# A change to a kernel

A Trainium2 kernel in Tile for eight cores. Each change is traced through the code before it is run; then its result is given, and at the end why.

## The inputs

From the reference program:

~~~python
kernel_name = 'mk_xattn_ffn_d1_seqx_r4_ccf8cf'
~~~

The reference program's inputs, by name, type and shape, before any split over the cores:

~~~text
x: bfloat16 [4, 512, 512]
ctx_1024: bfloat16 [4, 512, 256]
L0_xattn_in_proj_w: bfloat16 [512, 256]
L0_xattn_conv_w: bfloat16 [512, 4]
L0_xattn_conv_b: bfloat16 [512]
L0_xattn_x_proj_w: bfloat16 [48, 512]
L0_xattn_dt_proj_w: bfloat16 [512, 16]
L0_xattn_dt_proj_b: bfloat16 [512]
L0_xattn_A_log: bfloat16 [512, 16]
L0_xattn_D: bfloat16 [512]
L0_ffn_w_gate: bfloat16 [2048, 512]
L0_ffn_w_up: bfloat16 [2048, 512]
L0_ffn_w_down: bfloat16 [512, 2048]
~~~

## The kernel

This version passes the check below.

~~~python
import concourse.bass as bass
from concourse import mybir
F32 = mybir.dt.float32
BF = mybir.dt.bfloat16
AF = mybir.ActivationFunctionType
ALU = mybir.AluOpType
PSUM = bass.MemoryType.PSUM
P = 128
L = 512
NS = 16
CH = 128
NCH = L // CH
SEG = CH + 2
HN = 8
CHUNKS = [(0, 128), (128, 128), (256, 128), (384, 64), (448, 64)]
NK = len(CHUNKS)
LAST = NK - 1
LAT = 180
TICK = 3413.3
T0 = 8408
FILL_FROM = 36000
PATIENCE = 0
GATE_OFF = -10
SAME = 100
START = {"ACT": 18120, "DVE": 17600, "POOL": 12000, "PE": 15300, "SP": 15000, "DMA": 23840}
W_PRIO = [5, 15, 25]
BC_AT = {2: -20, 3: -20}
EXP_OFF = -25
HC_ENG = {(15, 0): "DVE", (15, 1): "DVE"}
BM_POOL = {1: -12, 4: -12, 8: -12}
GT_ENG = {2: "DVE", 3: "DVE", 4: "DVE"}
FPRIO = [60, 100, 130, 145, 160]
RS_BOOST = 20
class Task:
    def __init__(self, eng, dur, fn, deps, prio, lat, dma, ring, tmin, nolat, seq):
        self.eng, self.dur, self.fn, self.deps, self.prio = eng, dur, fn, deps, prio
        self.lat, self.dma, self.ring, self.tmin, self.nolat, self.seq = lat, dma, ring, tmin, nolat, seq
        self.start = self.done = None
class Ring:
    def __init__(self, n):
        self.n, self.order, self.readers = n, [], {}
    def release(self, task, readers):
        self.readers[task] = readers
    def ready(self):
        if len(self.order) < self.n:
            return 0
        readers = self.readers[self.order[-self.n]]
        if any(r.start is None for r in readers):
            return None
        return max(r.done for r in readers)
class Sched:
    def __init__(self, filler=None):
        self.left, self.n, self.filler, self.cols = [], 0, filler, {}
    def pe_time(self, at, cols, count=True):
        while cols > 0:
            k = int((at + T0) // TICK)
            busy = self.cols.get(k - 1, 0) >= 3060
            rate = 1 / 0.833 if not busy else 1.95 if self.cols.get(k - 2, 0) >= 3060 else 2.4
            room = (k + 1) * TICK - T0 - at
            n = min(cols, max(room * rate, 1))
            if count:
                self.cols[k] = self.cols.get(k, 0) + n
            at += n / rate
            cols -= n
        return int(at) + 1
    def fill(self, at):
        if self.filler is None or at < FILL_FROM:
            return
        while at - self.free["PE"] > 350:
            self.filler()
            self.free["PE"] = self.pe_time(self.free["PE"], 128)
    def ring(self, n):
        return Ring(n)
    def add(self, eng, dur, fn, deps, prio, lat=None, dma=None, ring=None, tmin=0, nolat=()):
        self.n += 1
        t = Task(eng, dur, fn, list(deps), prio, LAT if lat is None else lat, dma, ring, tmin, list(nolat), self.n)
        self.left.append(t)
        return t
    def ready(self, t):
        r = t.tmin
        for d in t.deps:
            if d.start is None:
                return None
            r = max(r, d.done + (0 if d in t.nolat else SAME if d.eng == t.eng and not d.dma else d.lat))
        if t.ring is not None:
            k = t.ring.ready()
            if k is None:
                return None
            r = max(r, k)
        return r
    def run(self):
        free = self.free = dict(START)
        log = []
        while self.left:
            first, cand = {}, []
            for t in self.left:
                r = self.ready(t)
                if r is not None:
                    at = max(r, free[t.eng])
                    cand.append((at, t))
                    first[t.eng] = min(first.get(t.eng, at), at)
            pick = {}
            for at, t in cand:
                if at <= first[t.eng] + PATIENCE:
                    key = (t.prio, at, t.seq)
                    if t.eng not in pick or key < pick[t.eng][0]:
                        pick[t.eng] = (key, at, t)
            _, t = min((at, t.seq) for _, at, t in pick.values())
            at, t = next((at, x) for _, at, x in pick.values() if x.seq == t)
            t.start = at
            if t.eng == "PE":
                self.fill(at)
                t.dur = self.pe_time(at, t.dur / 0.833) - at
            free[t.eng] = at + t.dur
            t.done = at + t.dur
            if t.dma:
                free["DMA"] = max(free["DMA"], t.done) + t.dma
                t.done = free["DMA"]
            if t.ring is not None:
                t.ring.order.append(t)
            self.left.remove(t)
            log.append(t)
            t.fn()
        self.log = log
        return max(t.done for t in log)
EPS = 1e-5
GROUPS = [list(range(8))]
def input_shard_spec():
    bat = ("core_a", "core_b")
    all8 = ("core_a", "core_b", "hbm")
    return {
        "x": (bat, None, None),
        "ctx_1024": (bat, None, None),
        "L0_xattn_dt_proj_w": ("hbm", None),
        "L0_xattn_dt_proj_b": ("hbm",),
        "L0_xattn_A_log": ("hbm", None),
        "L0_xattn_D": ("hbm",),
        "L0_ffn_w_gate": (all8, None),
        "L0_ffn_w_up": (all8, None),
        "L0_ffn_w_down": (None, all8),
    }
def kernel(tc, ins, outs):
    nc = tc.nc
    V, S, G, T, SP = nc.vector, nc.scalar, nc.gpsimd, nc.tensor, nc.sync
    out = outs[0]
    from contextlib import ExitStack
    with ExitStack() as es:
        sb = es.enter_context(tc.tile_pool(name="sb", bufs=1))
        w1 = es.enter_context(tc.tile_pool(name="w1", bufs=2))
        pp = es.enter_context(tc.tile_pool(name="pp", bufs=2, space=PSUM))
        py = es.enter_context(tc.tile_pool(name="py", bufs=2, space=PSUM))
        pf = es.enter_context(tc.tile_pool(name="pf", bufs=1, space=PSUM))
        es.enter_context(tc.manual_schedule())
        pr_es = ExitStack()
        pr = pr_es.enter_context(tc.tile_pool(name="pr", bufs=1))
        def t(shape, dt, name):
            return sb.tile(shape, dt, name=name)
        def tp(shape, dt, name):
            return pr.tile(shape, dt, name=name)
        def flat(x):
            return x[:].rearrange("p a b -> p (a b)")
        wgT = t([P, 8, 4 * 256], BF, "wgT")
        wuT = t([P, 8, 4 * 256], BF, "wuT")
        wdT = t([P, 8, 2 * 512], BF, "wdT")
        wgs = t([P, 4, 256], BF, "wgs")
        wus = t([P, 4, 256], BF, "wus")
        wds = t([P, 2, 512], BF, "wds")
        xsend = [t([P, 8, ln // 4], BF, f"xsend{c}") for c, (_, ln) in enumerate(CHUNKS)]
        xrecv = [t([P, 8, ln // 4], BF, f"xrecv{c}") for c, (_, ln) in enumerate(CHUNKS)]
        oshape = [[P, 256]] * 3 + [[64, 256], [32, 512]]
        osend = [t(sh, BF, f"osend{c}") for c, sh in enumerate(oshape)]
        orecv = [t([sh[0], 8, sh[1]], BF, f"orecv{c}") for c, sh in enumerate(oshape)]
        shared = [wgT[:], wuT[:], wdT[:]] + [a[:] for a in xrecv] + [a[:] for a in orecv]
        ctx_sb = tp([P, 4, 256], BF, "ctx_sb")
        W_sb = tp([P, 4, 256], BF, "W_sb")
        cw_sb = tp([P, 4, 4], BF, "cw_sb")
        cb_sb = tp([P, 4], BF, "cb_sb")
        xp_sb = tp([P, 512], BF, "xp_sb")
        dtw_sb = tp([P, 2, P], BF, "dtw_sb")
        al_sb = tp([P, 2, NS], BF, "al_sb")
        dtb_sb = tp([P, 2], BF, "dtb_sb")
        D_sb = t([P, 2], BF, "D_sb")
        xz = tp([P, 2, L], BF, "xz")
        xc = t([P, 4, 256], BF, "xc")
        wg_sb = tp([P, 2, 512], BF, "wg_sb")
        wu_sb = t([P, 2, 512], BF, "wu_sb")
        wd_sb = t([P, 4, 256], BF, "wd_sb")
        ctx_src = ins["ctx_1024"][0].rearrange("(lb p) d -> p lb d", p=P)
        ones = t([P, P], BF, "ones")
        onesd = t([P, P], BF, "onesd")
        ident = t([P, P], BF, "ident")
        V.memset(ones[:], 1.0)
        G.affine_select(
            out=ident[:], in_=ones[:], compare_op=ALU.is_equal, fill=0.0, base=0,
            pattern=[[-1, P]], channel_multiplier=1,
        )
        G.memset(xp_sb[:], 0.0)
        G.memset(dtw_sb[:], 0.0)
        S.preload_act_table_set("exp_and_others")
        SP.dma_start(out=W_sb[:], in_=ins["L0_xattn_in_proj_w"][:, :].rearrange("(et p) d -> p et d", p=P))
        SP.dma_start(out=cw_sb[:], in_=ins["L0_xattn_conv_w"][:, :].rearrange("(et p) k -> p et k", p=P))
        SP.dma_start(out=ctx_sb[:], in_=ctx_src)
        SP.dma_start(out=al_sb[:], in_=ins["L0_xattn_A_log"][:, :].rearrange("(et p) n -> p et n", p=P))
        SP.dma_start(out=wg_sb[:], in_=ins["L0_ffn_w_gate"][:, :].rearrange("(hb p) d -> p hb d", p=P))
        SP.dma_start(out=xp_sb[0:48, :], in_=ins["L0_xattn_x_proj_w"][:, :])
        SP.dma_start(out=cb_sb[:], in_=ins["L0_xattn_conv_b"][:].rearrange("(et p) -> p et", p=P))
        SP.dma_start(out=dtw_sb[:, :, 0:16], in_=ins["L0_xattn_dt_proj_w"][:, :].rearrange("(et p) r -> p et r", p=P))
        SP.dma_start(out=dtb_sb[:], in_=ins["L0_xattn_dt_proj_b"][:].rearrange("(et p) -> p et", p=P))
        hs = SP.snap(SP.partition_id() % 2)
        SP.dma_start(
            out=xz[:], in_=ins["x"][0][bass.ds(hs * 256, 256), :].rearrange("(et p) l -> p et l", p=P)
        )
        hv = V.snap(V.partition_id() % 2)
        SP.dma_start(out=wu_sb[:], in_=ins["L0_ffn_w_up"][:, :].rearrange("(hb p) d -> p hb d", p=P))
        SP.dma_start(out=wd_sb[:], in_=ins["L0_ffn_w_down"][:, :].rearrange("(db p) h -> p db h", p=P))
        SP.dma_start(out=D_sb[:], in_=ins["L0_xattn_D"][:].rearrange("(et p) -> p et", p=P))
        SP.dma_start(
            out=xc[:], in_=ins["x"][0][:, bass.ds(hs * 256, 256)].rearrange("(lb p) e -> p lb e", p=P)
        )
        nsem = 3 + 2 * NK
        cc = es.enter_context(tc.collective(replica_groups=GROUPS, shared_outs=shared, sems=nsem))
        sems = list(cc.sems)
        def bcast(dst, src, sem, **kw):
            inc = cc.remote_dma_broadcast_einops(dst, src, remote_sem=sem, **kw)
            cc.wait_inc(sem, inc, acquire=[dst])
        V.memset(onesd[:], 1.0 / 512.0)
        epst = t([P, 1], F32, "epst")
        V.memset(epst[:], EPS)
        nonesd = t([P, P], BF, "nonesd")
        V.memset(nonesd[:], -1.0 / 512.0)
        xin = tp([P, 4, 3 + L], BF, "xin")
        V.memset(xin[:, :, 0:3], 0.0)
        NAB = 4
        abuf = [t([P, HN, SEG], F32, f"abuf{i}") for i in range(NAB)]
        bbuf = [t([P, HN, SEG], BF, f"bbuf{i}") for i in range(NAB)]
        for i in range(NAB):
            G.memset(abuf[i][:, :, 0:2], 0.0)
            G.memset(bbuf[i][:, :, 0:2], 0.0)
        def late_memsets():
            for i in range(2):
                G.memset(aL[i][:, :, :, 0:2], 0.0)
                for j in range(2):
                    G.memset(bL[i][j][:, :, 0:2], 0.0)
        aL = [t([P, 2, NS, 66], F32, f"aL{i}") for i in range(2)]
        bL = [[t([P, NS, 66], BF, f"bL{i}{j}") for j in range(2)] for i in range(2)]
        mhalf = t([P, 2], F32, "mhalf")
        G.memset(mhalf[:], -0.5)
        nb = [0]
        slots = [(pp, "pro"), (pp, "pro"), (py, "y"), (py, "y"), (pf, "g"), (pf, "g"), (pf, "u"), (pf, "o")]
        def bank(shape, dt):
            pool, tag = slots[nb[0] % 8]
            nb[0] += 1
            return pool.tile(shape, dt, name="bk_" + tag, tag=tag, bufs=2 if tag == "g" else None)
        def transposes(blocks, ncols=1024):
            ps = bank([P, ncols], BF)
            for i, blk in enumerate(blocks):
                T.transpose(ps[:, i * P:(i + 1) * P], blk, ident[:])
            return ps
        ctxT = tp([P, 2, L], BF, "ctxT")
        WT = tp([P, 2, 512], BF, "WT")
        diagw = tp([P, 4, 4, P], BF, "diagw")
        xpT = tp([P, 4, P], BF, "xpT")
        dtT = tp([P, 256], BF, "dtT")
        u = tp([P, 4, L], BF, "u")
        xdbl = t([P, L], BF, "xdbl")
        delta = t([P, 2, L], F32, "delta")
        du = t([P, 2, L], BF, "du")
        uown = t([P, 2, L], BF, "uown")
        Bbc = t([P, 3, NS, CH], BF, "Bbc")
        Cbc = t([P, 3, NS, CH], BF, "Cbc")
        bc_dram = nc.dram_tensor("bc_dram", [NCH, 32, CH], BF)
        HL = 256
        wps = bank([P, P], F32)
        for i in range(26):
            T.matmul(wps[:], ones[:], ones[:], start=True, stop=True)
        for e2 in range(2):
            ps = transposes([W_sb[:, et, db * P:(db + 1) * P] for db in range(2) for et in (2 * e2, 2 * e2 + 1)], 512)
            dst, src = WT[:, :, e2 * 256:e2 * 256 + 256], ps[:].rearrange("p (a b) -> p a b", a=2)
            if e2 == 0:
                S.copy(dst, src)
            else:
                V.tensor_copy(dst, src)
        for lh in range(2):
            ps = transposes([ctx_sb[:, lb, db * P:(db + 1) * P] for db in range(2) for lb in range(2 * lh, 2 * lh + 2)], 512)
            dst, src = ctxT[:, :, lh * 256:lh * 256 + 256], ps[:].rearrange("p (a b) -> p a b", a=2)
            if lh == 1:
                S.copy(dst, src)
            else:
                V.tensor_copy(dst, src)
        def taps(eng, et):
            for k in range(4):
                eng.tensor_scalar(diagw[:, et, k, :], ident[:], cw_sb[:, et, k:k + 1], None, ALU.mult)
        taps(V, 0)
        taps(V, 1)
        taps(G, 3)
        aexp = t([P, 2, NS], F32, "aexp")
        Aneg = t([P, 2, NS], F32, "Aneg")
        S.activation(aexp[:], al_sb[:], AF.Exp)
        G.tensor_scalar(Aneg[:], aexp[:], -1.0, None, ALU.mult)
        def inproj(l0):
            for e2 in range(2):
                ps = bank([P, 2, HL], F32)
                for e in range(2):
                    et = 2 * e2 + e
                    for db in range(2):
                        T.matmul(ps[:, e, :], WT[:, db, et * P:(et + 1) * P], ctxT[:, db, l0:l0 + HL], start=db == 0, stop=db == 1)
                dst = xin[:, 2 * e2:2 * e2 + 2, 3 + l0:3 + l0 + HL]
                if e2 == 0:
                    S.copy(dst, ps[:])
                else:
                    V.tensor_copy(dst, ps[:])
        cb_f = t([P, 4], F32, "cb_f")
        def conv(l0, e2):
            ps = bank([P, 2, HL], F32)
            for e in range(2):
                et = 2 * e2 + e
                for k in range(4):
                    T.matmul(ps[:, e, :], diagw[:, et, k, :], xin[:, et, l0 + k:l0 + k + HL], start=k == 0, stop=k == 3)
            for e in range(2):
                et = 2 * e2 + e
                S.activation(u[:, et, l0:l0 + HL], ps[:, e, :], AF.Silu, bias=cb_f[:, et:et + 1])
        inproj(0)
        taps(V, 2)
        inproj(256)
        S.preload_act_table_set("silu_and_others")
        V.tensor_copy(cb_f[:], cb_sb[:])
        ps = transposes([wg_sb[:, hb, db * P:(db + 1) * P] for db in range(4) for hb in range(2)])
        V.tensor_copy(flat(wgs), ps[:])
        bcast(wgT[:], flat(wgs), sems[0], repeat="R p f -> S p R f")
        st = t([P, 2, 6], F32, "st")
        mv = t([P, 2, 2], F32, "mv")
        for et in range(2):
            V.bn_stats(st[:, et, :], xz[:, et, :])
        for et in range(2):
            V.bn_aggr(mv[:, et, :], st[:, et, :])
        ve = t([P, 2], F32, "ve")
        rstd = t([P, 2], F32, "rstd")
        V.tensor_scalar(ve[:], mv[:, :, 1], EPS, None, ALU.add)
        G.tensor_tensor(rstd[:], ve[:], mhalf[:, 0:2], ALU.pow)
        ps = transposes([xp_sb[:, et * P:(et + 1) * P] for et in range(4)], 512)
        V.tensor_copy(flat(xpT), ps[:])
        ps = transposes([dtw_sb[:, et, :] for et in range(2)], 256)
        V.tensor_copy(dtT[:], ps[:])
        zt = xz
        sz = t([P, 2, L], BF, "sz")
        dtb_f = t([P, 2], F32, "dtb_f")
        V.tensor_copy(dtb_f[:], dtb_sb[:])
        conv(0, 0)
        conv(0, 1)
        conv(256, 0)
        def xproj(l0):
            ps = bank([P, HL], F32)
            for et in range(4):
                T.matmul(ps[:], xpT[:, et, :], u[:, et, l0:l0 + HL], start=et == 0, stop=et == 3)
            V.tensor_copy(xdbl[:, l0:l0 + HL], ps[:])
        def bounce(src, c0):
            SP.dma_start(
                out=bc_dram[c0:c0 + 2, :, :].rearrange("c n l -> n c l"), in_=src.rearrange("n (c l) -> n c l", c=2),
            )
        def dtproj(l0):
            ps = bank([P, 2, HL], F32)
            for et in range(2):
                T.matmul(ps[:, et, :], dtT[:, et * P:(et + 1) * P], xdbl[:, l0:l0 + HL], start=True, stop=True)
            return ps
        def softplus(ps, l0):
            for et in range(2):
                S.activation(delta[:, et, l0:l0 + HL], ps[:, et, :], AF.Softplus, bias=dtb_f[:, et:et + 1])
        def own(l0):
            V.tensor_copy(uown[:, :, l0:l0 + HL], u[:, bass.ds(hv * 2, 2), l0:l0 + HL])
        def mkdu(l0):
            V.tensor_tensor(du[:, :, l0:l0 + HL], delta[:, :, l0:l0 + HL], uown[:, :, l0:l0 + HL], ALU.mult)
        def load_bc(c, which):
            if which == 0:
                SP.dma_start(out=Bbc[:, c % 3, :, :], in_=bc_dram[c, 0:16, :].partition_broadcast(P))
            else:
                SP.dma_start(out=Cbc[:, c % 3, :, :], in_=bc_dram[c, 16:32, :].partition_broadcast(P))
        for et in range(2):
            V.tensor_scalar(zt[:, et, :], xz[:, et, :], mv[:, et, 0:1], rstd[:, et:et + 1], ALU.subtract, ALU.mult)
        xproj(0)
        bounce(xdbl[16:48, 0:256], 0)
        load_bc(0, 0)
        load_bc(0, 1)
        load_bc(1, 0)
        load_bc(1, 1)
        S.activation(flat(sz), flat(zt), AF.Silu)
        conv(256, 1)
        S.preload_act_table_set("softplus")
        pe0 = dtproj(0)
        xproj(256)
        pe1 = dtproj(256)
        softplus(pe0, 0)
        softplus(pe1, 256)
        S.preload_act_table_set("exp_and_others")
        own(0)
        own(256)
        mkdu(0)
        slots_ = [(c, et, hf * HN, HN) for c in range(NCH - 1) for et in range(2) for hf in range(2)]
        slots_ += [(c, et, 0, NS) for c in (NK - 2, NK - 1) for et in range(2)]
        def abv(g):
            c, et, n0, nn = slots_[g]
            if nn == HN:
                return abuf[g % NAB][:], bbuf[g % NAB][:]
            return aL[et][:, c - (NK - 2), :, :], bL[et][c - (NK - 2)][:]
        def exps(j, lo=0, hi=HN):
            c, et, hf = j // 4, (j % 4) // 2, j % 2
            for n in range(lo, hi):
                nn = hf * HN + n
                src = delta[:, et, c * CH:(c + 1) * CH]
                if c < NCH - 1:
                    dst = abuf[j % NAB][:, n, 2:]
                else:
                    dst, src = aL[et][:, :, nn, 2:], src.rearrange("p (a b) -> p a b", a=2)
                S.activation(dst, src, AF.Exp, scale=Aneg[:, et, nn:nn + 1])
        def bcv(buf, g):
            c, et, n0, nn = slots_[g]
            l0, ln = CHUNKS[c]
            return buf[:, (l0 // CH) % 3, n0:n0 + nn, l0 % CH:l0 % CH + ln]
        def bmul(g, eng, half=None):
            c, et, n0, nn = slots_[g]
            l0, ln = CHUNKS[c]
            lo, hi = (0, nn) if half is None else (half * nn // 2, (half + 1) * nn // 2)
            eng.tensor_tensor(
                abv(g)[1][:, lo:hi, 2:], du[:, et, l0:l0 + ln].unsqueeze(1).to_broadcast([P, hi - lo, ln]), bcv(Bbc, g)[:, lo:hi, :], ALU.mult,
            )
        mkdu(256)
        xT = t([P, 2, L], BF, "xT")
        xd2 = t([P, 2, CH], BF, "xd2")
        diagD = t([P, 2, P], BF, "diagD")
        wgv = wgT[:].rearrange("p r (d h) -> p r d h", d=4)
        wuv = wuT[:].rearrange("p r (d h) -> p r d h", d=4)
        wdv = wdT[:].rearrange("p r (h d) -> p r h d", h=2)
        def mk_diagD():
            for et in range(2):
                V.tensor_scalar(diagD[:, et, :], ident[:], D_sb[:, et:et + 1], None, ALU.mult)
        pr_es.close()
        wk = es.enter_context(tc.tile_pool(name="wk", bufs=2, reuse_waits="tile"))
        def centred(c):
            r = xrecv[c]
            tk = CHUNKS[c][1] // 8
            def rt(i):
                return r[:].rearrange("p (b i) t -> p b i t", i=2).rearrange("p b h (e t) -> p b (h e) t", e=2)[:, :, i, :]
            xcp = pp.tile([P, 4, 4, tk], F32, name="xcp", tag="pro")
            T.matmul(xcp[:], ident[:], flat(r), start=True, stop=False)
            for j in range(4):
                T.matmul(xcp[:], nonesd[:], rt(j).unsqueeze(2).to_broadcast([P, 4, 4, tk]), start=False, stop=j == 3)
            return xcp
        def flat3(x):
            return x[:].rearrange("p a b c -> p (a b c)")
        def squares(xcp, tk):
            sq = wk.tile([P, 4, 4 * tk], BF, name="sq", tag="sq")
            S.activation(sq[:].rearrange("p d (b t) -> p b d t", b=4), xcp[:], AF.Square)
            xcn = wk.tile([P, 4, 4, tk], BF, name="xcn", tag="xcn")
            S.copy(flat3(xcn), flat3(xcp))
            return sq, xcn
        def scaled(xcn, rb, tk):
            xn = wk.tile([P, 4, 4, tk], BF, name="xn", tag="xn")
            V.tensor_tensor(xn[:], xcn[:], rb.rearrange("p (b t) -> p b t", b=4).unsqueeze(2).to_broadcast([P, 4, 4, tk]), ALU.mult)
            return xn
        def proj(ps, wv, xn, blocks):
            for i, H in enumerate(blocks):
                for d in range(4):
                    T.matmul(ps[:, i, :], wv[:, H // 2, d, (H % 2) * P:(H % 2 + 1) * P], xn[:, :, d, :], start=d == 0, stop=d == 3)
        def down(o, gt, tok, blocks, last):
            for i, H in enumerate(blocks):
                for d in range(4):
                    T.matmul(
                        o[:, :, d, :], wdv[:, H // 2, H % 2, d * P:(d + 1) * P], gt[:, i * tok:(i + 1) * tok],
                        start=False, stop=last and d == 3 and i == len(blocks) - 1,
                    )
        def residual(o, c):
            T.matmul(o[:], ident[:], flat(xrecv[c]), start=True, stop=False)
        def gather(c):
            bcast(orecv[c][:], osend[c][:], sems[3 + NK + c], repeat="R p f -> S p R f")
        def store(c, engs):
            l0, ln = CHUNKS[c]
            tk = ln // 8
            nq = 512 // oshape[c][1]
            i = 0
            for k in range(nq):
                for b in range(4):
                    engs[i % len(engs)].dma_start(
                        out=out[b, l0:l0 + ln, :].rearrange("(R t) (k d) -> t R k d", t=tk, k=nq)[:, :, k, :],
                        in_=orecv[c][k * 4 * tk + b * tk:k * 4 * tk + b * tk + tk, :, :],
                    )
                    i += 1
        ybank = py.tile([P, 4, CH], F32, name="ybank", tag="y")
        fbank = py.tile([P, 512], F32, name="fbank", tag="y")
        sch = Sched(lambda: T.matmul(fbank[:, 0:P], ones[:], ident[:], start=True, stop=True))
        add = sch.add
        hcs, ys, hh, st_ = {}, {}, {}, {}
        ring_h, ring_hc, ring_y, ring_pp = sch.ring(3), sch.ring(3), sch.ring(4), sch.ring(2)
        ring_g, ring_u, ring_o = sch.ring(2), sch.ring(1), sch.ring(1)
        rings_wk = {}
        def wring(tag, n=2):
            return rings_wk.setdefault(tag, sch.ring(n))
        NB = len(slots_)
        def pe_transposes(key, blocks):
            def fn():
                st_[key] = transposes(blocks)
            return fn
        t_wu0 = add("PE", 870, pe_transposes("wu", [wu_sb[:, hb, db * P:(db + 1) * P] for db in range(4) for hb in range(2)]), [], -30)
        t_wd0 = add("PE", 870, pe_transposes("wd", [wd_sb[:, db, hb * P:(hb + 1) * P] for hb in range(2) for db in range(4)]), [], -29)
        t_xt0 = add("PE", 870, pe_transposes("xT", [xc[:, lb, et * P:(et + 1) * P] for et in range(2) for lb in range(4)]), [], -28)
        t_wu1 = add("ACT", 947, lambda: S.copy(flat(wus), st_["wu"][:]), [t_wu0], W_PRIO[0])
        t_wd1 = add("ACT", 947, lambda: S.copy(flat(wds), st_["wd"][:]), [t_wd0], W_PRIO[1])
        t_xT = add("ACT", 947, lambda: S.copy(flat(xT), st_["xT"][:]), [t_xt0], W_PRIO[2])
        t_wu2 = add("POOL", 60, lambda: bcast(wuT[:], flat(wus), sems[1], repeat="R p f -> S p R f"), [t_wu1], -20, dma=5825, lat=1400)
        t_dD = add("DVE", 326, mk_diagD, [], 2)
        t_lm = add("POOL", 300, late_memsets, [], -60)
        t_exp, t_bm, t_scan, t_hc, t_carry, t_acc, t_gate = {}, {}, {}, {}, {}, {}, {}
        t_bc = {0: ([], []), 1: ([], [])}
        prio = lambda g, d=0: 10 * g + d
        def mk_wd2():
            return add("POOL", 60, lambda: bcast(wdT[:], flat(wds), sems[2], repeat="R p f -> S p R f"), [t_wd1, t_a2a[0]], -20, dma=5825, lat=1400)
        def mk_late(c):
            free = [] if c == 2 else [t_wd2]
            a = add("POOL", 230, lambda: G.tensor_copy(xd2[:, c % 2, :], xdbl[:, c * CH:(c + 1) * CH]), free, prio(BC_AT[c]), tmin=0)
            b = add("SP", 360, lambda: SP.dma_start(out=bc_dram[c, :, :], in_=xd2[16:48, c % 2, :]), [a], prio(BC_AT[c]), dma=91, lat=1900)
            return b
        def mk_late2(c, b, bdeps, cdeps):
            tb = add("SP", 360, lambda: load_bc(c, 0), [b] + bdeps, prio(BC_AT[c], 1), dma=1589, lat=1000)
            tc_ = add("SP", 360, lambda: load_bc(c, 1), [b] + cdeps, prio(BC_AT[c], 2), dma=1589, lat=1000)
            t_bc[c] = ([tb], [tc_])
        def do_scan(g):
            c, et, n0, nn = slots_[g]
            ln = CHUNKS[c][1]
            a, b = abv(g)
            h = hh[g] = wk.tile([P, nn, ln + 2], BF, name="h", tag="h", bufs=3)
            V.tensor_tensor_scan(
                h[:].rearrange("p n s -> p (n s)"), a.rearrange("p n s -> p (n s)"),
                b.rearrange("p n s -> p (n s)"), 0.0, ALU.mult, ALU.add,
            )
        def do_hc(g, part, eng):
            c, et, n0, nn = slots_[g]
            if part == 0:
                hcs[g] = wk.tile([P, nn, CHUNKS[c][1]], BF, name="hc", tag="hc", bufs=3)
            lo, hi = part * nn // 2, (part + 1) * nn // 2
            eng.tensor_tensor(hcs[g][:, lo:hi, :], hh[g][:, lo:hi, 2:], bcv(Cbc, g)[:, lo:hi, :], ALU.mult)
        def do_carry(g):
            c, et, n0, nn = slots_[g]
            ln = CHUNKS[c][1]
            h = hh[g]
            if g < 8:
                G.tensor_copy(bbuf[g % NAB][:, :, 1], h[:, :, ln + 1])
            elif g < 12:
                G.tensor_copy(bL[et][0][:, n0:n0 + nn, 1], h[:, :, ln + 1])
            else:
                G.tensor_copy(bL[et][1][:, :, 1], h[:, :, ln + 1])
        def do_acc(g, part):
            c, et, n0, nn = slots_[g]
            l0, ln = CHUNKS[c]
            if n0 == 0 and part == 0:
                ys[c, et] = ybank[:, (2 * c + et) % 4, 0:ln]
                T.matmul(ys[c, et], diagD[:, et, :], uown[:, et, l0:l0 + ln], start=True, stop=False)
            lo, hi = part * nn // 2, (part + 1) * nn // 2
            for n in range(lo, hi):
                T.matmul(ys[c, et], ident[:], hcs[g][:, n, :], start=False, stop=n0 + n == NS - 1)
        def do_gate1(c, et):
            l0, ln = CHUNKS[c]
            gt = st_["gt", c, et] = wk.tile([P, ln], BF, name="gt", tag="gt")
            V.tensor_tensor(gt[:], ys[c, et], sz[:, et, l0:l0 + ln], ALU.mult)
        def do_gate2(c, et):
            l0, ln = CHUNKS[c]
            V.tensor_tensor(
                xsend[c][:].rearrange("p s (e t) -> p s e t", e=2)[:, :, et, :],
                st_["gt", c, et][:].rearrange("p (s t) -> p s t", s=8),
                xT[:, et, l0:l0 + ln].rearrange("p (s t) -> p s t", s=8), ALU.add,
            )
        lsrc = {}
        t_a2a = {}
        for g in range(NB):
            c, et, n0, nn = slots_[g]
            l0, ln = CHUNKS[c]
            ch = l0 // CH
            if g == 4:
                t_wd2 = mk_wd2()
            if g in (8, 12):
                b = mk_late(ch)
                old = [x for x in range(4)] if ch == 3 else []
                mk_late2(ch, b, [y for x in old for y in t_bm[x]], [y for x in old for y in t_hc[x]])
            js = [g] if g < 12 else {12: [12, 13], 13: [14, 15]}.get(g, [])
            for j in js:
                dep = [t_scan[j - 4]] if 4 <= j < 12 else [t_lm] if j >= 12 else []
                t_exp[j] = [
                    add("ACT", 586, lambda j=j, k=k: exps(j, 2 * k, 2 * k + 2), dep, prio(g, EXP_OFF)) for k in range(4)
                ]
            if g < 12:
                ed = t_exp[g]
            else:
                ed = t_exp[12 + 2 * et] + t_exp[13 + 2 * et]
            bd = ([t_scan[g - 4]] if 4 <= g < 12 else [t_lm] if g >= 12 else []) + t_bc[ch][0]
            tb0 = 20060 if g < 4 else 23250 if g < 8 else 0
            if g in BM_POOL:
                b1 = add("POOL", 1107, lambda g=g: bmul(g, G, 0), bd, prio(g, BM_POOL[g]), tmin=tb0)
                t_bm[g] = [b1, add("POOL", 1107, lambda g=g: bmul(g, G, 1), bd + [b1], prio(g, BM_POOL[g]), tmin=tb0, nolat=[b1])]
            else:
                t_bm[g] = [add("DVE", 602, lambda g=g: bmul(g, V), bd, prio(g, -12), tmin=tb0)]
            if g < 4:
                cr = []
            elif g < 12:
                cr = [t_carry[g - 4]]
            elif g < 14:
                cr = [t_carry[8 + 2 * et], t_carry[9 + 2 * et]]
            else:
                cr = [t_carry[g - 2]]
            t_scan[g] = add("DVE", 2216 if nn == HN else 2249, lambda g=g: do_scan(g), ed + t_bm[g] + cr, prio(g), ring=ring_h)
            t_hc[g] = []
            for part in range(2):
                e = HC_ENG.get((g, part), "POOL")
                t_hc[g].append(add(
                    e, 1107 if e == "POOL" else 335, lambda g=g, part=part, e=e: do_hc(g, part, G if e == "POOL" else V),
                    [t_scan[g]] + t_bc[ch][1] + ([t_hc[g][0]] if part else []), prio(g, 3), ring=ring_hc if part == 0 else None,
                    tmin=22000 if g < 4 else 24900 if g < 8 else 0, nolat=[t_hc[g][0]] if part else [],
                ))
            rel = list(t_hc[g])
            if g < 14:
                t_carry[g] = add("POOL", 137, lambda g=g: do_carry(g), [t_scan[g]] + ([t_lm] if g >= 8 else []), prio(g, 1))
                rel.append(t_carry[g])
            ring_h.release(t_scan[g], rel)
            first = n0 == 0
            for part in range(2):
                d = [t_hc[g][part]] + ([t_dD] + t_acc.get(g - 1, []) if first and part == 0 else [t_acc[g][0]] if part else t_acc[g - 1])
                t_acc.setdefault(g, []).append(add(
                    "PE", int(.833 * ln * (nn // 2 + (first and part == 0))), lambda g=g, part=part: do_acc(g, part), d, prio(g, -200),
                    ring=ring_y if first and part == 0 else None,
                ))
                if first and part == 0:
                    ystart = t_acc[g][0]
            ring_hc.release(t_hc[g][0], t_acc[g])
            if n0 + nn == NS:
                g2 = add("DVE", 270 + int(1.74 * ln), lambda c=c, et=et: (do_gate1(c, et), do_gate2(c, et)), t_acc[g] + [t_xT], prio(g, GATE_OFF))
                ring_y.release(ystart, [g2])
                t_gate[c, et] = g2
                if et == 1:
                    t_a2a[c] = add(
                        "POOL", 60, lambda c=c: bcast(xrecv[c][:], xsend[c][:], sems[3 + c], rearrange="R p S f -> S p R f"),
                        [t_gate[c, 0], t_gate[c, 1]], prio(g, -50), dma=180, lat=1400,
                    )
        W_RDY = [t_wu2, t_wd2]
        t_out = []
        def build_ffn(c, pr0):
            tk = CHUNKS[c][1] // 8
            tok = 4 * tk
            f = tok / 64
            npass = tok // 32
            nblk = 16 // npass
            s = {}
            cnt = [0]
            def p():
                cnt[0] += 1
                return pr0 + cnt[0] * .01
            def wt(key, shape, dt=BF, tag=None, bufs=None):
                s[key] = wk.tile(shape, dt, name=tag or key, tag=tag or key, **({"bufs": bufs} if bufs else {}))
                return s[key]
            pdma = [t_a2a[c]]
            def f_xcp():
                s["xcp"] = centred(c)
            a_xcp = add("PE", int(.833 * 1280 * f), f_xcp, pdma, p(), ring=ring_pp)
            def f_sq():
                S.activation(wt("sq", [P, 4, tok])[:].rearrange("p d (b t) -> p b d t", b=4), s["xcp"][:], AF.Square)
            a_sq = add("ACT", int(80 + 265 * f), f_sq, [a_xcp], p(), ring=wring("sq"))
            def f_xcn():
                S.copy(flat3(wt("xcn", [P, 4, 4, tk])), flat3(s["xcp"]))
            a_xcn = add("ACT", int(80 + 265 * f), f_xcn, [a_xcp], p(), ring=wring("xcn"))
            ring_pp.release(a_xcp, [a_sq, a_xcn])
            def f_var():
                s["var"] = pp.tile([P, tok], F32, name="var", tag="pro")
                for i in range(4):
                    T.matmul(s["var"][0:tok, 0:1], s["sq"][:, i, :], onesd[:, 0:1], start=i == 0, stop=i == 3)
            a_var = add("PE", 120, f_var, [a_sq], p(), ring=ring_pp)
            wring("sq").release(a_sq, [a_var])
            def f_vee():
                V.tensor_scalar(wt("vee", [tok, 1], F32)[:], s["var"][0:tok, 0:1], EPS, None, ALU.add)
            a_vee = add("DVE", 70, f_vee, [a_var], p(), ring=wring("vee"))
            ring_pp.release(a_var, [a_vee])
            def f_rs():
                G.tensor_tensor(wt("rs", [tok, 1], F32)[:], s["vee"][:], mhalf[0:tok, 0:1], ALU.pow)
                G.tensor_scalar(wt("dg", [tok, tok])[:], ident[0:tok, 0:tok], s["rs"][:, 0:1], None, ALU.mult)
            a_dg = add("POOL", 505 + 300, f_rs, [a_vee], p() - RS_BOOST, ring=wring("dg"))
            wring("vee").release(a_vee, [a_dg])
            def f_rb():
                s["rb"] = pp.tile([P, tok], F32, name="rb", tag="pro")
                T.matmul(s["rb"][:], ones[0:tok, :], s["dg"][:], start=True, stop=True)
            a_rb = add("PE", 60, f_rb, [a_dg], p(), ring=ring_pp)
            wring("dg").release(a_dg, [a_rb])
            def f_xn():
                s["xn"] = scaled(s["xcn"], s["rb"][:], tk)
            a_xn = add("DVE", int(70 + 267 * f), f_xn, [a_rb, a_xcn], p(), ring=wring("xn"))
            ring_pp.release(a_rb, [a_xn])
            wring("xcn").release(a_xcn, [a_xn])
            def f_proj(kind, q, part):
                half = nblk // 2
                if part == 0:
                    s[kind, q] = (
                        pf.tile([P, nblk, tok], F32, name="g", tag="g", bufs=2) if kind == "g" else pf.tile([P, nblk, tok], F32, name="up", tag="u")
                    )
                for i in range(part * half, part * half + half):
                    H = q * nblk + i
                    wv = wgv if kind == "g" else wuv
                    for d in range(4):
                        T.matmul(
                            s[kind, q][:, i, :], wv[:, H // 2, d, (H % 2) * P:(H % 2 + 1) * P], s["xn"][:, :, d, :], start=d == 0, stop=d == 3,
                        )
            def f_th(q):
                S.activation(wt(("th", q), [P, 512], tag="fth")[:], flat(s["g", q]), AF.Tanh, scale=0.5)
            def f_uc(q):
                S.activation(wt(("uc", q), [P, 512], tag="uc")[:], flat(s["u", q]), AF.Copy, scale=0.5)
            def f_sg(q):
                V.scalar_tensor_tensor(wt(("sg", q), [P, 512], tag="sg")[:], s["th", q][:], 1.0, flat(s["g", q]), ALU.add, ALU.mult)
            def f_gt(q, e):
                e.tensor_tensor(wt(("gated", q), [P, 512], tag="gated")[:], s["sg", q][:], s["uc", q][:], ALU.mult)
            last_proj = []
            a_gt = {}
            for q in range(npass):
                pj = {}
                for kind, rg in (("g", ring_g), ("u", ring_u)):
                    a = add("PE", 853, lambda kind=kind, q=q: f_proj(kind, q, 0), [a_xn] + ([t_wu2] if kind == "u" else []), p(), ring=rg)
                    b = add("PE", 853, lambda kind=kind, q=q: f_proj(kind, q, 1), [a], p(), nolat=[a])
                    pj[kind] = (a, b)
                    last_proj.append(b)
                a_th = add("ACT", 478, lambda q=q: f_th(q), [pj["g"][1]], p(), ring=wring("fth"))
                a_uc = add("ACT", 478, lambda q=q: f_uc(q), [pj["u"][1]], p(), ring=wring("uc"))
                ring_u.release(pj["u"][0], [a_uc])
                a_sg = add("DVE", 602, lambda q=q: f_sg(q), [a_th], p(), ring=wring("sg"))
                ring_g.release(pj["g"][0], [a_sg])
                wring("fth").release(a_th, [a_sg])
                e = GT_ENG.get(c, "POOL")
                a_gt[q] = add(e, 1107 if e == "POOL" else 335, lambda q=q, e=e: f_gt(q, G if e == "POOL" else V), [a_sg, a_uc], p(), ring=wring("gated"))
                wring("sg").release(a_sg, [a_gt[q]])
                wring("uc").release(a_uc, [a_gt[q]])
            wring("xn").release(a_xn, last_proj)
            def f_down(q, part):
                if q == 0 and part == 0:
                    s["o"] = pf.tile([P, 4, 4, tk], F32, name="o", tag="o")
                    residual(s["o"], c)
                half = nblk // 2
                for i in range(part * half, part * half + half):
                    H = q * nblk + i
                    for d in range(4):
                        T.matmul(
                            s["o"][:, :, d, :], wdv[:, H // 2, H % 2, d * P:(d + 1) * P], s["gated", q][:, i * tok:(i + 1) * tok],
                            start=False, stop=H == 15 and d == 3,
                        )
            prev = None
            for q in range(npass):
                ds = []
                for part in range(2):
                    x = add(
                        "PE", 853 + (220 if prev is None else 0), lambda q=q, part=part: f_down(q, part),
                        [a_gt[q], t_wd2] + ([prev] if prev else []), p(), ring=ring_o if prev is None else None, nolat=[prev] if prev else [],
                    )
                    if prev is None:
                        o_first = x
                    prev = x
                    ds.append(x)
                wring("gated").release(a_gt[q], ds)
            def f_x3():
                wt("x3", [P, 4, tok])
                if c == LAST:
                    S.copy(s["x3"][:].rearrange("p d (b t) -> p d b t", b=4), s["o"][:].rearrange("p b d t -> p d b t"))
                    return
                for h in range(2):
                    S.copy(
                        s["x3"][:, h::2, :].rearrange("p e (b t) -> p e b t", b=4),
                        s["o"][:, :, 2 * h:2 * h + 2, :].rearrange("p b e t -> p e b t"),
                    )
            a_x3 = add("ACT", 460, f_x3, [prev], p(), ring=wring("x3"))
            ring_o.release(o_first, [a_x3])
            def f_tr():
                s["tr"] = pp.tile([P, 512], BF, name="tr", tag="pro")
                if c == LAST:
                    for d in range(4):
                        T.transpose(s["tr"][0:tok, d * P:(d + 1) * P], s["x3"][:, d, :], ident[:])
                    return
                for q in range(2):
                    T.transpose(s["tr"][0:2 * tok, q * P:(q + 1) * P], s["x3"][:, 2 * q:2 * q + 2, :].rearrange("p a k -> p (a k)"), ident[:])
            a_tr = add("PE", 214, f_tr, [a_x3], p(), ring=ring_pp)
            wring("x3").release(a_x3, [a_tr])
            a_os = add("ACT", 340, lambda: S.copy(osend[c][:], s["tr"][0:osend[c].shape[0], 0:osend[c].shape[1]]), [a_tr], p())
            ring_pp.release(a_tr, [a_os])
            a_ga = add("POOL", 60, lambda: gather(c), [a_os], p(), dma=1460, lat=1400)
            t_out.append(add("SP", 2880, lambda: store(c, [SP, S] if c == LAST else [SP]), [a_ga], p()))
        for c in range(NK):
            build_ffn(c, FPRIO[c])
        sch.run()
~~~

## The check

Each version is built for the chip and then run in the instruction-level simulator with its race detector on. The run must end, and the outputs must be finite and agree with the reference within bounds. A version can fail by a data race, a semaphore race, a deadlock, NaN or inf, wrong values, a read of memory that it has not written, or a refusal by the build. The simulator fills memory that was never written with NaN and refuses most reads of bytes that still belong to an earlier tile. Tile gives a tile its slot at its first write; tiles of one tag take their slots in the order in which the code first writes them, while other ready work may be reordered; a deadlock over slots is found when the kernel is built.

## Change 1, to the kernel above

~~~diff
--- before.py
+++ after.py
@@ -21,6 +21,7 @@
 FILL_FROM = 36000
 PATIENCE = 0
 GATE_OFF = -10
+GATE_POOL = (0, 1, 2)
 SAME = 100
 START = {"ACT": 18120, "DVE": 17600, "POOL": 12000, "PE": 15300, "SP": 15000, "DMA": 23840}
 W_PRIO = [5, 15, 25]
@@ -167,7 +168,7 @@
         wds = t([P, 2, 512], BF, "wds")
         xsend = [t([P, 8, ln // 4], BF, f"xsend{c}") for c, (_, ln) in enumerate(CHUNKS)]
         xrecv = [t([P, 8, ln // 4], BF, f"xrecv{c}") for c, (_, ln) in enumerate(CHUNKS)]
-        oshape = [[P, 256]] * 3 + [[64, 256], [32, 512]]
+        oshape = [[P, 256]] * 3 + [[32, 512]] * 2
         osend = [t(sh, BF, f"osend{c}") for c, sh in enumerate(oshape)]
         orecv = [t([sh[0], 8, sh[1]], BF, f"orecv{c}") for c, sh in enumerate(oshape)]
         shared = [wgT[:], wuT[:], wdT[:]] + [a[:] for a in xrecv] + [a[:] for a in orecv]
@@ -239,10 +240,9 @@
         def late_memsets():
             for i in range(2):
                 G.memset(aL[i][:, :, :, 0:2], 0.0)
-                for j in range(2):
-                    G.memset(bL[i][j][:, :, 0:2], 0.0)
+                G.memset(bL[i][:, :, 0:2], 0.0)
         aL = [t([P, 2, NS, 66], F32, f"aL{i}") for i in range(2)]
-        bL = [[t([P, NS, 66], BF, f"bL{i}{j}") for j in range(2)] for i in range(2)]
+        bL = [t([P, NS, 66], BF, f"bL{i}") for i in range(2)]
         mhalf = t([P, 2], F32, "mhalf")
         G.memset(mhalf[:], -0.5)
         nb = [0]
@@ -400,7 +400,7 @@
             c, et, n0, nn = slots_[g]
             if nn == HN:
                 return abuf[g % NAB][:], bbuf[g % NAB][:]
-            return aL[et][:, c - (NK - 2), :, :], bL[et][c - (NK - 2)][:]
+            return aL[et][:, c - (NK - 2), :, :], bL[et][:]
         def exps(j, lo=0, hi=HN):
             c, et, hf = j // 4, (j % 4) // 2, j % 2
             for n in range(lo, hi):
@@ -471,18 +471,22 @@
             T.matmul(o[:], ident[:], flat(xrecv[c]), start=True, stop=False)
         def gather(c):
             bcast(orecv[c][:], osend[c][:], sems[3 + NK + c], repeat="R p f -> S p R f")
-        def store(c, engs):
+        def store(c):
             l0, ln = CHUNKS[c]
             tk = ln // 8
             nq = 512 // oshape[c][1]
-            i = 0
+            if nq == 1:
+                SP.dma_start(
+                    out=out[:, l0:l0 + ln, :].rearrange("b (t R) d -> b t (R d)", R=8),
+                    in_=orecv[c][:].rearrange("p R d -> p (R d)"),
+                )
+                return
             for k in range(nq):
                 for b in range(4):
-                    engs[i % len(engs)].dma_start(
-                        out=out[b, l0:l0 + ln, :].rearrange("(R t) (k d) -> t R k d", t=tk, k=nq)[:, :, k, :],
+                    SP.dma_start(
+                        out=out[b, l0:l0 + ln, :].rearrange("(t R) (k d) -> t R k d", t=tk, k=nq)[:, :, k, :],
                         in_=orecv[c][k * 4 * tk + b * tk:k * 4 * tk + b * tk + tk, :, :],
                     )
-                    i += 1
         ybank = py.tile([P, 4, CH], F32, name="ybank", tag="y")
         fbank = py.tile([P, 512], F32, name="fbank", tag="y")
         sch = Sched(lambda: T.matmul(fbank[:, 0:P], ones[:], ident[:], start=True, stop=True))
@@ -543,9 +547,9 @@
             if g < 8:
                 G.tensor_copy(bbuf[g % NAB][:, :, 1], h[:, :, ln + 1])
             elif g < 12:
-                G.tensor_copy(bL[et][0][:, n0:n0 + nn, 1], h[:, :, ln + 1])
+                G.tensor_copy(bL[et][:, n0:n0 + nn, 1], h[:, :, ln + 1])
             else:
-                G.tensor_copy(bL[et][1][:, :, 1], h[:, :, ln + 1])
+                G.tensor_copy(bL[et][:, :, 1], h[:, :, ln + 1])
         def do_acc(g, part):
             c, et, n0, nn = slots_[g]
             l0, ln = CHUNKS[c]
@@ -559,12 +563,12 @@
             l0, ln = CHUNKS[c]
             gt = st_["gt", c, et] = wk.tile([P, ln], BF, name="gt", tag="gt")
             V.tensor_tensor(gt[:], ys[c, et], sz[:, et, l0:l0 + ln], ALU.mult)
-        def do_gate2(c, et):
+        def do_gate2(c, et, eng=V):
             l0, ln = CHUNKS[c]
-            V.tensor_tensor(
+            eng.tensor_tensor(
                 xsend[c][:].rearrange("p s (e t) -> p s e t", e=2)[:, :, et, :],
-                st_["gt", c, et][:].rearrange("p (s t) -> p s t", s=8),
-                xT[:, et, l0:l0 + ln].rearrange("p (s t) -> p s t", s=8), ALU.add,
+                st_["gt", c, et][:].rearrange("p (t s) -> p s t", s=8),
+                xT[:, et, l0:l0 + ln].rearrange("p (t s) -> p s t", s=8), ALU.add,
             )
         lsrc = {}
         t_a2a = {}
@@ -588,7 +592,7 @@
                 ed = t_exp[g]
             else:
                 ed = t_exp[12 + 2 * et] + t_exp[13 + 2 * et]
-            bd = ([t_scan[g - 4]] if 4 <= g < 12 else [t_lm] if g >= 12 else []) + t_bc[ch][0]
+            bd = ([t_scan[g - 4]] if 4 <= g < 12 else [t_scan[g - 2]] if g >= 14 else [t_lm] if g >= 12 else []) + t_bc[ch][0]
             tb0 = 20060 if g < 4 else 23250 if g < 8 else 0
             if g in BM_POOL:
                 b1 = add("POOL", 1107, lambda g=g: bmul(g, G, 0), bd, prio(g, BM_POOL[g]), tmin=tb0)
@@ -628,8 +632,15 @@
                     ystart = t_acc[g][0]
             ring_hc.release(t_hc[g][0], t_acc[g])
             if n0 + nn == NS:
-                g2 = add("DVE", 270 + int(1.74 * ln), lambda c=c, et=et: (do_gate1(c, et), do_gate2(c, et)), t_acc[g] + [t_xT], prio(g, GATE_OFF))
-                ring_y.release(ystart, [g2])
+                if c in GATE_POOL:
+                    g1 = add("DVE", 70 + int(1.04 * ln), lambda c=c, et=et: do_gate1(c, et), t_acc[g], prio(g, GATE_OFF), ring=wring("gt"))
+                    ring_y.release(ystart, [g1])
+                    g2 = add("POOL", 90 + int(2 * ln), lambda c=c, et=et: do_gate2(c, et, G), [g1, t_xT], prio(g, -50))
+                    wring("gt").release(g1, [g2])
+                else:
+                    g2 = add("DVE", 270 + int(1.74 * ln), lambda c=c, et=et: (do_gate1(c, et), do_gate2(c, et)), t_acc[g] + [t_xT], prio(g, GATE_OFF), ring=wring("gt"))
+                    wring("gt").release(g2, [g2])
+                    ring_y.release(ystart, [g2])
                 t_gate[c, et] = g2
                 if et == 1:
                     t_a2a[c] = add(
@@ -756,7 +767,7 @@
                 wring("gated").release(a_gt[q], ds)
             def f_x3():
                 wt("x3", [P, 4, tok])
-                if c == LAST:
+                if c >= NK - 2:
                     S.copy(s["x3"][:].rearrange("p d (b t) -> p d b t", b=4), s["o"][:].rearrange("p b d t -> p d b t"))
                     return
                 for h in range(2):
@@ -768,7 +779,7 @@
             ring_o.release(o_first, [a_x3])
             def f_tr():
                 s["tr"] = pp.tile([P, 512], BF, name="tr", tag="pro")
-                if c == LAST:
+                if c >= NK - 2:
                     for d in range(4):
                         T.transpose(s["tr"][0:tok, d * P:(d + 1) * P], s["x3"][:, d, :], ident[:])
                     return
@@ -779,7 +790,7 @@
             a_os = add("ACT", 340, lambda: S.copy(osend[c][:], s["tr"][0:osend[c].shape[0], 0:osend[c].shape[1]]), [a_tr], p())
             ring_pp.release(a_tr, [a_os])
             a_ga = add("POOL", 60, lambda: gather(c), [a_os], p(), dma=1460, lat=1400)
-            t_out.append(add("SP", 2880, lambda: store(c, [SP, S] if c == LAST else [SP]), [a_ga], p()))
+            t_out.append(add("SP", 360 if c >= NK - 2 else 2880, lambda: store(c), [a_ga], p()))
         for c in range(NK):
             build_ffn(c, FPRIO[c])
         sch.run()
~~~

### Trace

1. The diff, hunk by hunk.
 - `GATE_POOL = (0, 1, 2)` is new.
 - `oshape` for chunk 3 goes from [64, 256] to [32, 512], so `osend3` and `orecv3` change.
 - `late_memsets`, `bL` and `abv`: four `bL` tiles become two, shared by chunks 3 and 4.
 - `store` uses SP only, the token map is `(t R)`, and chunks 3 and 4 use one DMA each.
 - `do_carry` drops the second `bL` index.
 - `do_gate2` gets an engine, and splits tokens `(t s)`.
 - `bd` for g >= 14 becomes `t_scan[g - 2]`.
 - Gates 0..2 are split into DVE and POOL tasks, with ring "gt" on all gates.
 - `f_x3` and `f_tr` take the last-chunk form for c >= 3.
 - The store task has a new cost.

2. Space. `bL` was 4 x 16*66*2 = 8448 bytes and is now 4224. `osend3` grows 512 to 1024, `orecv3` 8*256*2 = 4096 to 8*512*2 = 8192. Net: +4608 - 4224 = +384 bytes.
 Old `sb` total:
 - weights 49152 + 6144; xsend/xrecv 4096; osend/orecv 3072 + 24576, giving 87040.
 - D, xc, wu, wd 6176; constants 1056, giving 94272.
 - abuf/bbuf 24960; aL/bL 25344, giving 144576.
 - mhalf, xdbl, delta, du, uown 9248; Bbc/Cbc 24576, giving 178400.
 - small tiles with sz 2528; xT, xd2, diagD 3072, giving 184000.
 `pr` adds 27840: ctx/W 4096, small loads 1728, xz/wg 4096, xin 4128, ctxT/WT 4096, diagw 4096, xpT/dtT 1536, u 4096, which sums to 27872 with the separate 32-byte pads. The peak is now 184000 + 384 + 27872 = 212256 against about 208 KiB, so about 736 bytes remain. `wk` is about 25664, less than `pr`. The new layout fits, narrowly.

3. `bL` shared by g = 12 and 14 (et 0), and by 13 and 15 (et 1). Can `bmul(14)` overwrite `bL[0][:, :, 2:]` before scan 12 reads it? `bd` for g = 14 is `[t_scan[12]] + t_bc[3][0]`, and `Sched.ready` returns None until `t_scan[12]` has started. So the code emits scan 12 first, and the framework orders the write after the read. For g = 15 it is `t_scan[13]`. Closed.

4. Column 1 of `bL`. Carries 8 and 9 write `bL[0][:, 0:8, 1]` and `[8:16]`; 10 and 11 write `bL[1]`. Scans 12 and 13 depend on `t_carry[8 + 2 * et], t_carry[9 + 2 * et]`. Carry 12 writes `bL[0][:, :, 1]` after `t_scan[12]`, which has read the old carry, and scan 14 has `cr = [t_carry[12]]`. `h[:, :, ln + 1]` is column 65, the last of the 66. The write is to the right half in every trip.

5. The zeros. Does dropping `t_lm` from `bd` for g >= 14 let a memset come late? Scan 12 needs `t_exp[12..13]`, whose `dep` is `[t_lm]`, and bmul 14 follows scan 12. Column 0 is written by the memset alone and stays 0; `aL` columns 0 and 1 stay 0, so each segment restarts from its carry. Scan 14 reads chunk 4's column 1 from carry 12. Closed.

6. Split gates. `do_gate1` on DVE reads `ys` (PSUM) and `sz`, one PSUM input only. `do_gate2` on POOL reads `gt` and `xT` and writes `xsend`, all in SBUF. The Trainium skill's PSUM page bars GpSimd from PSUM; no operand here is there. Each POOL core works on its own 16 partitions, and `gt` comes from DVE, so no cross-core read between successive POOL instructions arises.

7. Tag "gt" has two slots and tiles now live across tasks. `wring("gt")` is `Ring(2)`. For the third gate, `readers[order[-2]]` is `[g2]` of the first, which must have started. So the read of tile 1 is emitted before the write of tile 3. At chunk 3 the task releases itself with `[g2]`, already started when it is in `order`. POOL's g2 needs only g1 and `t_xT`, so the ring cannot close a cycle. No slot deadlock.

8. `ring_y.release(ystart, [g1])`: g1 is the only reader of the `ybank` quarter. Chunk 2, et 0 uses quarter 4 % 4 = 0, after g1 of chunk 0. A `start=True` there clears the bank's bits, but the preceding group is complete through `t_acc.get(g - 1)`, and the data of finished quarters stays. `t_a2a[c]` waits for both `t_gate`, now POOL's g2, so `xsend` is whole. Transposes "wu", "wd" and "xT" take bank numbers 20, 21, 22 (slots g, g, u); their ACT copies still precede the first `f_proj`, because the chain through `t_xT` remains in g2 and copies with lower W_PRIO go first.

9. Token map. Sender: token l = t*8 + s goes to core s, column t, in both `gt` and `xT`. Per-token FFN work does not see l. Receiver R holds tokens t*8 + R. Store for c < 3: `(t R) (k d) -> t R k d` at `[:, :, k, :]` gives [16, 8, 256] against `orecv` rows `k*64 + b*16 ..`, [16, 8, 256]. These rows come from the transpose of (a, b, t) with a = k, as before. The x3 pairing of `h::2` is unchanged. The map is consistent.

10. Chunks 3 and 4: tok = 32, tk = 8. `f_tr` writes `tr[0:32, d*128..]` for d 0..3, all 512 columns, and `osend` reads [0:32, 0:512]. The partition is b*8 + t. The store's `out` is [4, 8, 4096] with strides b, 8*512, 1; `(R d)` merges because R steps 512 elements. `in_` is [32, 4096]. Element order: row b*8 + t holds R*512 + d, matching `out[b, l0 + 8t + R, d]`. Values agree.

11. Does the DMA accept [4, 8, 4096] against [32, 4096]? Both have 131072 elements in the same flattened order. The source steps partitions only in dim 0, as the skill requires, and the HWDGE engine choice is per slowest dim, 4 and 32, giving k = 4, far below the descriptor limit. Whether the builder demands equal shapes is not shown, so this stays an open risk, not a finding.

12. SP-only stores: ACT no longer issues any. `orecv` is acquired by `cc.wait_inc(..., acquire=[dst])` in `bcast` before the store task, which depends on `a_ga`. Semaphore indices `3 + c` and `3 + NK + c` are unchanged, and every core emits the same order. Bbc/Cbc slot 0 is still reloaded only after `t_bm[0..3]` and `t_hc[0..3]`.

13. Weighing. No race, stale read or slot cycle was found. The riskiest new access is bmul 14 into the shared `bL[0]`, closed by `[t_scan[g - 2]] if g >= 14`. The residual doubts are the one-DMA store's unequal shapes and the 736 bytes left at the prologue peak. The forecast is that the version passes.

Verdict before the run: it passes the check (chance of passing: 80 in 100).

### Result

The version passed the check.

## Why change 1 passed

A near version read memory that it had not written, or went out of bounds:

~~~text
concourse.bass_interp.WorkerFailure: Worker process crashed during simulation: 1 (exit code 1), 3 (exit code 1), 5 (exit code 1), 7 (exit code 1), 8 (exit code 1)
Worker 1 raised ValueError: orecv3_138: access pattern [[32768, 4], [1, 32768]] at element offset 0, with 2-byte elements, spans bytes [0, 65536) of each partition, counted from the tensor's first byte there, but the tensor's bytes there are [0, 8192). On trn2 a run past the end does not wrap into the next partition: it lands on whatever is allocated after the tensor in the same one. Keep the access inside the tensor, or allocate one tensor that covers the whole range
[cut]
~~~

From that version to this one:

~~~diff
--- before.py
+++ after.py
@@ -479,5 +479,5 @@
                 SP.dma_start(
                     out=out[:, l0:l0 + ln, :].rearrange("b (t R) d -> b t (R d)", R=8),
-                    in_=orecv[c][:].rearrange("p R d -> p (R d)").rearrange("(b t) f -> b t f", b=4),
+                    in_=orecv[c][:].rearrange("p R d -> p (R d)"),
                 )
                 return
~~~

The easiest place to break was the new single-DMA store for chunks 3 and 4. `orecv[c]` is [32, 8, 512]: 32 partitions, each holding 4096 bf16 elements, or 8192 bytes. The passing line `in_=orecv[c][:].rearrange("p R d -> p (R d)")` leaves partitions in dim 0 and one run of 4096 elements after it. Only the DRAM side is shaped [4, 8, 4096], and both sides flatten in the same order: row b*8 + t, then R*512 + d.

The near version added `.rearrange("(b t) f -> b t f", b=4)`. That put t, a partition step, in a later dim. With a row of 4096 elements, t and f merged to 8*4096 = 32768, hence the message's `[[32768, 4], [1, 32768]]`. It spans 65536 bytes where the tensor has 8192. The rule is in the message and in the Trainium skill's SBUF and DMA pages: partitions come from dim 0 alone, and a run past the row's end stays in the same partition. On a chip the near version would read other tiles' bytes (not run).

The shared `bL` also holds. `[t_scan[g - 2]] if g >= 14` has scan 12 or 13 emitted before `bmul` overwrites the buffer, and `cr = [t_carry[g - 2]]` supplies the carry. The POOL half of the gate touches SBUF only.

The trace in hindsight. The forecast was right. Step 11 decided the store: "The source steps partitions only in dim 0". Steps 3 to 5 closed the shared `bL`, and step 7 the "gt" ring.

Step 2 is false in "small loads 1728" and "which sums to 27872": the small loads are 32 + 32 + 1024 + 512 + 64 + 32 = 1696, and `pr` sums to 27840. The peak is therefore 212224, not "212256", and about 600 bytes remain, not "736"; step 13 repeats the wrong 736.

The result settles step 11's doubt, "Whether the builder demands equal shapes": [4, 8, 4096] against [32, 4096] was accepted. It also settles that the prologue fits. Step 8's claim that the weight copies precede the first `f_proj` rested on schedule priorities, not on a printed dependency for "wu" and "wd".

To carry over. When several stores are folded into one DMA, write out the SBUF side's [step, count] pairs and check that only dim 0 steps partitions and that the rest stays within one partition's row; do the blocking on the DRAM side.
